# A change to a kernel

A Trainium2 kernel in raw Bass. Each change is traced through the code before it is run; then its result is given, and at the end why.

## The inputs

The reference program's inputs, by name, type and shape:

~~~text
L0_attn_a_hidden_states: float32 [2, 2048, 256]
L0_attn_a_Wq: float32 [256, 256]
L0_attn_a_Wk: float32 [256, 256]
L0_attn_a_Wv: float32 [256, 256]
L0_attn_a_Wc: float32 [256, 256]
L0_attn_a_terrace_mix: float32 [64]
L0_attn_a_index_decays: float32 [16, 64]
L0_attn_a_mega_decays: float32 [16]
L0_attn_b_w_gate: float32 [256, 4]
L0_attn_b_w_q: float32 [256, 128]
L0_attn_b_w_k: float32 [4, 256, 128]
L0_attn_b_w_v: float32 [4, 256, 256]
L0_attn_b_w_gk1: float32 [4, 256, 16]
L0_attn_b_w_gk2: float32 [4, 16, 128]
L0_attn_b_b_gk: float32 [4, 128]
L0_attn_b_w_ks: float32 [256, 128]
L0_attn_b_w_vs: float32 [256, 256]
L0_attn_b_w_gk1s: float32 [256, 16]
L0_attn_b_w_gk2s: float32 [16, 128]
L0_attn_b_b_gks: float32 [128]
L0_attn_b_w_g: float32 [256, 256]
L0_attn_b_w_o: float32 [256, 256]
L0_attn_b_norm_w: float32 [64]
L0_ffn_gate_w: float32 [16, 256]
L0_ffn_w_gate: float32 [16, 256, 128]
L0_ffn_w_up: float32 [16, 256, 128]
L0_ffn_w_down: float32 [16, 128, 256]
L0_ffn_ws_gate: float32 [256, 128]
L0_ffn_ws_up: float32 [256, 128]
L0_ffn_ws_down: float32 [128, 256]
~~~

## The kernel

This version passes the check below. Parts that the changes do not touch are left out, as marked.

~~~python
import numpy as np
import concourse.bass as bass
from concourse import mybir
from contextlib import ExitStack
F32 = mybir.dt.float32
BF16 = mybir.dt.bfloat16
U32 = mybir.dt.uint32
ALU = mybir.AluOpType
ACT = mybir.ActivationFunctionType
AX = mybir.AxisListType
ds = bass.ds
P = 128
B, L, D = 2, 2048, 256
T = B * L
KC = D // P
NT = L // P
LN_EPS = 1e-5
H, DH, SEG = 16, 16, 64
R = L // SEG
# ... lines 20 to 22 left out
CW = 512
EV = DH + 1
# ... lines 25 to 27 left out
SLOTS = 6
class Mem:
    def __init__(self, nc, ctx, tag):
        self.nc, self.ctx, self.tag = nc, ctx, tag
        self.sems = []
        ctx.callback(self.clear)
    def sb(self, name, shape, dt=F32):
        return self.ctx.enter_context(self.nc.sbuf_tensor(self.tag + name, shape, dt))
    def ps(self, name, shape, dt=F32):
        return self.ctx.enter_context(self.nc.psum_tensor(self.tag + name, shape, dt))
    def sem(self, name):
        self.sems.append(self.nc.alloc_semaphore(self.tag + name))
        return self.sems[-1]
    def clear(self):
        self.nc.clear_and_free_semaphores(self.sems)
# ... lines 43 to 48 left out
def make_identity(pool, ident, made):
    pool.memset(ident[:, :], 0.0).then_inc(made, 1)
    pool.wait_ge(made, 1)
    pool.affine_select(out=ident[:, :], in_=ident[:, :], compare_op=ALU.not_equal, fill=1.0, base=0,
# ... lines 53 to 59 stand in the diff
        W = G * P
        NS = T // W
# ... lines 62 to 81 stand in the diff
        p_k = [m.ps(f"k{j}", [P, 2, D]) for j in range(2)]
        tmix, dec = m.sb("tmix", [P, 1]), m.sb("dec", [P, H])
        lam, lam_raw = m.sb("lam", [R, H]), m.sb("lam_raw", [R, H])
        gap, gap_i = m.sb("gap", [R, R]), m.sb("gap_i", [R, R], mybir.dt.int32)
        cin, cmade, s_lam, cdone, cut, spread = (m.sem(k) for k in ("const_in", "const_made", "lam", "const_done", "cut", "spread"))
        w_in, made, ones_set = m.sem("w_in"), m.sem("made"), m.sem("ones_set")
        x_in = [m.sem(f"x_in{n}") for n in range(NS)]
        s_stat, s_var, s_varied, s_rstd, s_nb, s_hn = (m.sem(k) for k in ("stat", "var", "varied", "rstd", "nbias", "hn"))
        s_gate, s_T1 = m.sem("gate_exp"), m.sem("gate_sum")
        s_T, s_hT, s_qk, s_full = (m.sem(k) for k in ("T", "hT", "qk", "full"))
# ... lines 92 to 99 stand in the diff
        def _(sp):
            for n in range(NS):
                if n:
                    sp.dma_start(x_s[:, n, :, :], x[n * W:(n + 1) * W, :].rearrange("(t p) d -> p t d", p=P)
                                 ).then_inc(x_in[n], 16)
                else:
# ... lines 106 to 110 left out
                    sp.dma_start(lam_raw[:, :], mega_decays.to_broadcast([R, H])).then_inc(cin, 16)
# ... lines 112 to 114 left out
            for n in range(NS):
                b, st, u = n // NSB, n % NSB, n % 2
                if n == NSB + 1:
                    for v in range(2):
                        sp.wait_ge(stored[0][v], NSB // 2 * 6 * 16)
                    sp.wait_ge(tok_out[0], NSB * 16)
                    slot = 0
                    for lo, hi in Q_PARTS:
                        for p in range(lo, hi):
                            sp.dma_start(sq[slot * DH:(slot + 1) * DH, 0, :], q_parts[p, 0:DH, :]).then_inc(head_in, 16)
                            slot += 1
                if n == NSB + 2:
                    slot = 0
                    for p, reps in enumerate(K_REPS):
                        for _ in range(reps):
                            sp.dma_start(sk[slot * DH:(slot + 1) * DH, 0, :], k_parts[p, 0:DH, :]).then_inc(head_in, 16)
                            slot += 1
                    sp.dma_start(kh[:, 0, :], k_tok[0, :, :]).then_inc(head_in, 16)
                    sp.dma_start(vh[:, 0, :], v_tok[0, :, :]).then_inc(head_in, 16)
                    sp.dma_start(vs[0:SEG, 0, EV:NT * EV], v_tok[0, SEG:P, 0:(NT - 1) * EV]).then_inc(head_in, 16)
                    sp.dma_start(vs[SEG:P, 0, :], v_tok[0, 0:SEG, :]).then_inc(head_in, 16)
                for i, j in enumerate(ORDER):
# ... lines 137 to 149 stand in the diff
                        sp.dma_start(decay[j * R:(j + 1) * R, :, :], decay[0:R, :, :]).then_inc(spread, 16)
                if st % 2:
                    t0, t1 = (st - 1) * G, (st + 1) * G
# ... lines 153 to 167 stand in the diff
            pool.memset(ident[:, :], 0.0).then_inc(made, 1)
            pool.wait_ge(made, 2)
            pool.affine_select(out=ident[:, :], in_=ident[:, :], compare_op=ALU.not_equal, fill=1.0, base=0,
                               pattern=[[-1, P]], channel_multiplier=1).then_inc(made, 1)
            pool.memset(eid[:, :, :], 0.0).then_inc(cmade, 1)
# ... lines 173 to 187 left out
            pool.tensor_copy(identb[:, :], ident[:, :]).then_inc(made, 1)
            for z in range(2):
                ins = pool.tensor_copy(mask[:, z, :].rearrange("p (s c) -> p s c", s=2),
                                       mask32[:, :].unsqueeze(1).to_broadcast([P, 2, TW]))
            ins.then_inc(made, 1)
# ... lines 193 to 210 stand in the diff
                                       pattern=[[0, H], [1, R]], channel_multiplier=-1).then_inc(cut, 1)
            pool.wait_ge(g_p2, 2 * NS)
        @block.vector
        def _(dve):
# ... lines 215 to 240 left out
            nc.vector.reciprocal(tw[:, :], tw_1[:, :])
            for n in range(NS):
                u = n % 2
                if n >= 2:
# ... lines 245 to 270 stand in the diff
        def _(act):
            def normalise(n):
                act.wait_ge(s_nb, n + 1)
                if n:
                    act.wait_ge(s_T, n * KC)
                for t in range(G):
                    ins = nc.scalar.activation(hn[:, t, :], x_s[:, n, t, :], ACT.Identity, bias=nbias[:, n, t:t + 1],
                                               scale=rstd[:, n, t:t + 1])
                ins.then_inc(s_hn, 1)
            def keep_turned(n):
                for k in range(KC):
# ... lines 282 to 284 left out
                    nc.scalar.copy(hT[:, n % 2, k, :], p_T[k][:, :]).then_inc(s_hT, 1)
            def keep_full(n, i):
                j = ORDER[i]
                act.wait_ge(s_qk, 4 * n + i + 1)
# ... lines 289 to 307 stand in the diff
            nc.scalar.activation(tw_e[:, :], tmix[:, :], ACT.Exp, scale=-1.0).then_inc(s_gate, 1)
            for u in range(2):
                nc.scalar.activation(eid[u * SEG:(u + 1) * SEG, :, u], dec[u * SEG:(u + 1) * SEG, :],
# ... lines 311 to 314 left out
            for h in range(H):
                nc.scalar.activation(decay[0:R, h, :], gap[:, :], ACT.Exp, scale=lam[:, h:h + 1]).then_inc(cdone, 1)
# ... lines 317 to 330 left out
        def _(pe):
# ... lines 332 to 340 left out
            def dims(n, i):
# ... lines 342 to 344 left out
                for k in range(KC):
                    ins = nc.tensor.matmul(p_qk[v % 3][:, :], wqk_s[:, j // 2, k, j % 2 * P:(j % 2 + 1) * P],
                                           hT[:, n % 2, k, :], start=(k == 0), stop=(k == KC - 1))
                ins.then_inc(s_qk, 1)
            def values(n, i):
                if n or i:
                    pe.wait_ge(s_vv, 2 * n + i)
                for t in range(2):
                    at = (2 * i + t) * P
                    for k in range(KC):
                        ins = nc.tensor.matmul(p_v[:, t, :], hT[:, n % 2, k, at:at + P], wv_s[:, k, :], start=(k == 0),
                                               stop=(k == KC - 1))
                ins.then_inc(s_v, 1)
            def turn_keys(n, i):
                pe.wait_ge(s_full, 4 * n + 2)
                if n:
                    pe.wait_ge(s_kk, 2 * (n - 1) + i + 1)
                for t in range(2):
# ... lines 363 to 369 stand in the diff
            for n in range(NS):
                pe.wait_ge(s_hT, (n + 1) * KC)
                for i in range(4):
# ... lines 373 to 379 left out
CH = 1024
NQ = 4
KK = 3
# ... lines 383 to 391 stand in the diff
        NG = NHEAD * NQ
        PAD = R - 2
        NB = CH // P
# ... lines 395 to 398 left out
        def blocks(q):
            every = [(s, j, c0, w) for s, t in enumerate(QUADS[q]) for j, (c0, w) in enumerate(chunks(t))]
            small = [[b for b in every if b[3] == w] for w in sorted({b[3] for b in every if b[3] <= CW})]
# ... lines 402 to 408 stand in the diff
            return g // NQ * UH + first[g % NQ] + k
        def unit_end(g):
            return unit(g, 0) + 1 + len(units[g % NQ])
        e_at = [P * t * (t - 1) // 2 for t in range(NT)]
        kvo = m.sb("kvo", [P, NT, KVW])
        E = m.sb("E", [P, P * NT * (NT - 1) // 2 + 4 * P])
        Tt = m.sb("Tt", [P, NQ, NQ, TW])
        TTs = m.sb("TTs", [P, 2, NQ * P])
        mn, rs = m.sb("mn", [P, NQ, NQ, KK]), m.sb("rs", [P, NQ, NQ, KK])
        top, diff = m.sb("top", [P, 2, NQ]), m.sb("diff", [P, 2, NQ, KK])
        f, fr = m.sb("f", [P, NQ, NQ, KK]), m.sb("fr", [P, NQ, KK])
        half = m.sb("half", [P, NQ, P // 2])
# ... lines 421 to 427 left out
        S = [m.ps(f"S{j}", [P, CH]) for j in range(NS_B)]
        pcs = m.ps("pcs", [P, CW])
        M = m.ps("M", [P, CW])
        s_ready = m.sem("ready")
# ... lines 432 to 439 left out
        s_TT, s_TTs, s_O, s_invt, s_Y = m.sem("TT"), m.sem("TTs"), m.sem("OT"), m.sem("inv_t"), m.sem("Y")
        s_P, s_pc, s_pT, s_pTs = m.sem("pcs_mm"), m.sem("pcs_copy"), m.sem("pcsT_mm"), m.sem("pcsT_copy")
        s_kvo, s_KV, s_kvr, s_K2 = m.sem("kvo"), m.sem("KV"), m.sem("kvr"), m.sem("K2")
        s_own, kvc_in, s_keep = m.sem("own"), m.sem("kvc_in"), m.sem("keep")
# ... lines 444 to 447 left out
        def _(sp):
            def load_qk(n):
                u, slot = n % 2, 0
                for lo, hi in Q_PARTS:
                    for part in range(lo, hi):
                        sp.dma_start(sq[slot * DH:(slot + 1) * DH, u, :],
                                     q_parts[part, n * DH:(n + 1) * DH, :]).then_inc(qk_in[u], 16)
                        slot += 1
                slot = 0
                for part, reps in enumerate(K_REPS):
                    for _ in range(reps):
                        sp.dma_start(sk[slot * DH:(slot + 1) * DH, u, :],
                                     k_parts[part, n * DH:(n + 1) * DH, :]).then_inc(qk_in[u], 16)
                        slot += 1
            def load_kv(n):
                u = n % 2
                sp.dma_start(kh[:, u, :], k_tok[n, :, :]).then_inc(kv_in[u], 16)
                sp.dma_start(vh[:, u, :], v_tok[n, :, :]).then_inc(kv_in[u], 16)
                sp.dma_start(vs[0:SEG, u, EV:NT * EV], v_tok[n, SEG:P, 0:(NT - 1) * EV]).then_inc(kv_in[u], 16)
                sp.dma_start(vs[SEG:P, u, :], v_tok[n, 0:SEG, :]).then_inc(kv_in[u], 16)
            load_qk(1)
            load_kv(1)
# ... lines 470 to 475 stand in the diff
                    load_kv(n + 2)
                sp.wait_ge(s_kvn, n + 1)
                sp.dma_start(kv_dram[n, :, :, :].rearrange("d r e -> r d e"),
                             kvn[:, n % 2, :].rearrange("r (d e) -> r d e", d=DH)).then_inc(kv_out[n % 2], 16)
                if n == H + 1:
                    for u in range(2):
                        sp.wait_ge(kv_out[u], 16 * (n // 2 + 1))
                    sp.dma_start(kvc[:, :, :, :], kv_dram[0:H, :, :, :].rearrange("(j h) d r e -> (h d) j r e", j=KC)
                                 ).then_inc(kvc_in, 16)
                    sp.dma_start(q0[:, :, :], q_full[:, 0:4 * P].rearrange("(k p) t -> p k t", k=KC)).then_inc(ahead, 16)
                    sp.dma_start(x0[:, :, :], rows(x, 0, 4)).then_inc(ahead, 16)
                    sp.dma_start(wc_s[:, :, :], wc).then_inc(ahead, 16)
            sp.wait_ge(ahead, 48)
            for u in range(2):
                sp.wait_ge(kv_out[u], 16 * (NHEAD // 2))
# ... lines 491 to 498 stand in the diff
            def differences(g):
                pool.wait_ge(s_top, g + 1)
                pool.tensor_tensor(diff[:, g % 2, :, :], mn[:, g % NQ, :, :],
                                   top[:, g % 2, :].unsqueeze(2).to_broadcast([P, NQ, KK]), ALU.subtract
                                   ).then_inc(s_diff, 1)
            def totals(g):
# ... lines 505 to 507 left out
                pool.tensor_tensor(fr[:, :, :], f[:, q, :, :], rs[:, q, :, :], ALU.mult).then_inc(s_w, 1)
# ... lines 509 to 512 left out
            def shares(g):
# ... lines 514 to 521 left out
                pool.tensor_tensor(c2[:, g % 2, :, :, PAD:PAD + 2],
                                   fi[:, :, :].unsqueeze(3).to_broadcast([P, NQ, KK, 2]),
                                   eid[:, h, :].unsqueeze(1).unsqueeze(1).to_broadcast([P, NQ, KK, 2]),
                                   ALU.mult).then_inc(s_c2, 1)
            def diag_sums(g):
# ... lines 527 to 534 left out
                    pool.tensor_tensor(half[:, :, 0:w], half[:, :, 0:w], half[:, :, w:2 * w], ALU.add).then_inc(s_half, 1)
                    step += 1
                pool.wait_ge(s_half, step)
                pool.tensor_tensor(rs[:, g % NQ, :, 0], half[:, :, 0], half[:, :, 1], ALU.add).then_inc(s_ds, 1)
# ... lines 539 to 544 stand in the diff
                        pool.wait_ge(s_KV, n)
                k3 = kh[:, u, :].rearrange("p (t d) -> p t d", t=NT)
                v3 = vh[:, u, :].rearrange("p (t e) -> p t e", t=NT)
                for t in range(t0, t1):
                    ins = pool.tensor_tensor(kvo[:, t, 0:DH * DH].rearrange("p (d e) -> p d e", d=DH),
                                             k3[:, t, :].unsqueeze(2).to_broadcast([P, DH, DH]),
                                             v3[:, t, 0:DH].unsqueeze(1).to_broadcast([P, DH, DH]), ALU.mult)
                if t1 == NT:
# ... lines 553 to 570 left out
            pool.memset(own[:, :, :], 1.0).then_inc(s_own, 1)
# ... lines 572 to 588 left out
        def _(act):
            act.wait_ge(s_ready, 1)
# ... lines 591 to 614 left out
            def keep_pcs(n):
# ... lines 616 to 618 left out
                nc.scalar.copy(pcs_s[:, :], pcs[:, :]).then_inc(s_pc, 1)
            def keep_pcsT(n):
# ... lines 621 to 623 left out
                nc.scalar.copy(pcsT[:, :], M[:, :]).then_inc(s_pTs, 1)
            def keep_kvr(n):
# ... lines 626 to 628 left out
                nc.scalar.copy(kvr[:, :], M[:, 0:KVW]).then_inc(s_kvr, 1)
            window_exps(0)
            for k in range(1, 1 + len(units[0])):
                exps(0, k)
            for g in range(NG):
                n, q = divmod(g, NQ)
# ... lines 635 to 640 stand in the diff
                        if n and k == last and q == 0:
                            keep_pcs(n - 1)
                        if n and k == 4 and q == 1:
                            keep_pcsT(n - 1)
# ... lines 645 to 651 left out
        def _(dve):
            nc.vector.tensor_scalar(keep[:, :], tw[:, :], 1.0 / SCALE, -1.0 / SCALE, ALU.mult, ALU.add).then_inc(s_keep, 1)
            dve.wait_ge(s_ready, 1)
# ... lines 655 to 698 left out
            def normalise(n):
                u = n % 2
                dve.wait_ge(s_K2, n + 1)
                nc.vector.tensor_scalar(den[:, :], M[0:R, DH * DH:KVW], NOISE_EPS, None, ALU.add).then_inc(s_den, 1)
# ... lines 703 to 709 left out
            for k in range(1, 1 + len(units[0])):
                minima(0, k)
            tops(0)
            for g in range(NG):
# ... lines 714 to 721 left out
                window_minima(g + 1)
                for k in range(1, 1 + len(units[(g + 1) % NQ])):
                    minima(g + 1, k)
                    if k == 1:
# ... lines 726 to 732 stand in the diff
                tops(g + 1)
            dve.wait_ge(s_keep, 1)
            normalise(NHEAD - 1)
        @block.tensor
        def _(pe):
            def window(g):
# ... lines 739 to 744 left out
                for b in range(2):
                    for x in STRIPS:
                        nc.tensor.matmul(S[v % NS_B][x, b * CW:b * CW + 2 * TW], identb[:, x],
                                         mask[:, 1 if q == 0 and b == 0 else 0, :], start=True, stop=True)
# ... lines 749 to 790 left out
            def values(g):
# ... lines 792 to 795 left out
                if g == 0:
                    pe.wait_ge(s_ready, 3)
# ... lines 798 to 852 left out
            def decayed(n):
                pe.wait_ge(s_kvr, n + 1)
                pe.wait_ge(s_Y, min(n * NQ + NQ + 4, NG))
                nc.tensor.matmul(M[0:R, 0:KVW], decay[:, n % H, :], kvr[:, :], start=True, stop=True).then_inc(s_K2, 1)
# ... lines 857 to 862 left out
            def next_scores(g, k):
                if g + 1 < NG and k <= len(units[(g + 1) % NQ]):
                    scores(g + 1, k)
            for g in range(NG):
# ... lines 867 to 870 left out
                next_scores(g, 1)
                turned(g)
                next_scores(g, 2)
                sums_of(g - 1, 0, (0, 1))
                sums_of(g - 1, 2, (0,))
# ... lines 876 to 883 stand in the diff
                next_scores(g, 5)
                if n and q == 1:
                    turn_pcs(n - 1)
# ... lines 887 to 894 left out
def phase_merge(nc, x, q_full, Y, kvc, q0, x0, wc_s, kv_dram, own, state, keep, hx, K):
    with ExitStack() as ctx:
        m = Mem(nc, ctx, "mg_")
        G = 2
        W = G * P
# ... lines 900 to 902 left out
        ident = m.sb("ident", [P, P])
# ... lines 904 to 912 left out
        varied, half, rstd, shift, nbias = (m.sb(k, [P, NR]) for k in ("varied", "half", "rstd", "shift", "nbias"))
        s_stat, s_var, s_rstd, s_hn = (m.sem(k) for k in ("stat", "var", "rstd", "hn"))
        made, kv_in = m.sem("made"), m.sem("kv_in")
        q_in, x_in = ([m.sem(f"{k}{c}") for c in range(NS // 2)] for k in ("q_in", "x_in"))
        s_state, s_lin, s_y, s_T, s_yT, s_zmm, s_z = (m.sem(k) for k in ("state", "lin", "y", "T", "yT", "zmm", "z"))
# ... lines 918 to 934 left out
        def _(pool):
            pool.memset(ident[:, :], 0.0).then_inc(made, 1)
# ... lines 937 to 965 left out
        def _(act):
            for n in range(NS):
# ... lines 968 to 970 left out
                nc.scalar.copy(yT[:, n % 2, :, :], p_T[n % 2][:, :, :]).then_inc(s_yT, 1)
# ... lines 972 to 979 left out
        def _(dve):
# ... lines 981 to 995 left out
            def stats_of(k):
                dve.wait_ge(s_z, 2 * k + 2)
                for a in range(k * 4, (k + 1) * 4):
                    nc.vector.bn_stats(stats[:, a, :], Y[:, a, :]).then_inc(s_stat, 1)
# ... lines 1000 to 1055 left out
NE, MH, TOPK = 16, 128, 2
ROUTE_SCALE = 2.5
MIN_SUM = 1e-20
NTT = T // P
# ... lines 1060 to 1064 left out
def phase_moe(nc, acc, tw, gate, w_gu, w_down, xs, yb, memory_rows, x_out, tag, hx, K):
    with ExitStack() as ctx:
        m = Mem(nc, ctx, tag)
        I32 = mybir.dt.int32
        G = 4
        W = G * P
        NS = T // W
        NB = 6
# ... lines 1073 to 1078 left out
        ident = m.sb("ident", [P, P])
# ... lines 1080 to 1092 left out
        varied, half = m.sb("varied", [P, NTT]), m.sb("half", [P, NTT])
        hT = m.sb("hT", [P, 2, KC, W])
# ... lines 1095 to 1107 left out
        before, step_at = m.sb("before", [P, NE]), m.sb("step_at", [P, NE])
# ... lines 1109 to 1126 left out
        s_stat, s_var, s_rstd, s_hn = (m.sem(k) for k in ("stat", "var", "rstd", "hn"))
        s_T, s_hT, s_log, s_ex, s_chain = (m.sem(k) for k in ("T", "hT", "log", "ex", "chain"))
# ... lines 1129 to 1138 left out
        s_mix, stored, blanked, cleared = m.sem("mix"), m.sem("stored"), m.sem("blanked"), m.sem("cleared")
# ... lines 1140 to 1148 left out
        def _(sp):
# ... lines 1150 to 1185 left out
            sp.wait_ge(stored, NTS * 16)
# ... lines 1187 to 1242 left out
        def _(act):
# ... lines 1244 to 1254 left out
            for n in range(NS):
                u = n % 2
                for k in range(KC):
# ... lines 1258 to 1260 left out
                    nc.scalar.copy(hT[:, u, k, :], p_T[k][:, :]).then_inc(s_hT, 1)
# ... lines 1262 to 1275 left out
            for t in range(NTILE + 1):
                if t < NTILE:
# ... lines 1278 to 1280 left out
                    nc.scalar.copy(xT[:, t % 2, :, :].rearrange("p k t -> p (k t)"), p_T[t % 2][:, 0:D]).then_inc(s_xTs, 1)
# ... lines 1282 to 1286 left out
            for i in range(NTS if x_out is not None else 0):
                act.wait_ge(s_mix, (i + 1) * TG * TOPK)
                act.dma_start(rows(x_out, i * TG * P, TG), acc[:, i * TG:(i + 1) * TG, :]).then_inc(stored, 16)
        @block.vector
        def _(dve):
# ... lines 1292 to 1313 left out
            for n in range(NS):
                u = n % 2
                t0, t1 = n * G, (n + 1) * G
# ... lines 1317 to 1338 left out
                nc.vector.tensor_copy(hx[:, t0:t1, D + 1], idx_f[:, :, 1]).then_inc(s_e2, 1)
# ... lines 1340 to 1361 left out
                nc.vector.tensor_copy(slot[:, t0:t1, :], slot_f[:, :, :]).then_inc(s_slot, 1)
# ... lines 1363 to 1386 left out
            nc.vector.tensor_scalar(spread[:, 0, :], ident[:, :], pe_j[:, 0:1], None, ALU.mult).then_inc(s_spread, 1)
# ... lines 1388 to 1391 left out
            nc.vector.tensor_scalar(spread[:, 1, :], ident[:, :], row_j[:, 0:1], None, ALU.mult).then_inc(s_spread, 1)
# ... lines 1393 to 1433 left out
        def _(pe):
# ... lines 1435 to 1529 left out
            def turn_h(t):
# ... lines 1531 to 1533 left out
                nc.tensor.transpose(bank[2 + t % 2][:, 0:P], hd[:, t % 2, :], ident[:, :]).then_inc(s_hT2, 1)
# ... lines 1535 to 1557 left out
GH, GK, GV = 4, 32, 64
# ... lines 1559 to 1561 left out
def phase_route(nc, acc, tw_f, yb, w_gate, gx, hT_dram, tw_dram, weights, w_gk1t, w_gk2, w12):
    with ExitStack() as ctx:
        m = Mem(nc, ctx, "rt_")
        I32 = mybir.dt.int32
        G = 4
        W = G * P
        NS = T // W
        NB = 5
        SETS = ((0, 1), (1, 3), (3, 5), (5, NS))
        ident = m.sb("ident", [P, P])
# ... lines 1572 to 1575 left out
        half = m.sb("half", [P, NTT])
# ... lines 1577 to 1583 left out
        hT = m.sb("hT", [P, 2, KC, W])
# ... lines 1585 to 1610 left out
        def _(sp):
# ... lines 1612 to 1625 left out
            for n in range(NS):
                t0 = first_tile(n)
# ... lines 1628 to 1690 left out
        def _(act):
            act.wait_ge(made, 14)
            def front(n):
                t0 = first_tile(n)
# ... lines 1695 to 1699 left out
            def keep(n):
# ... lines 1701 to 1720 left out
        def _(dve):
            dve.wait_ge(made, 14)
            def stats_of(n):
                u, t0 = n % NB, first_tile(n)
# ... lines 1725 to 1745 left out
            for n in range(NS):
                t0, t1 = first_tile(n), first_tile(n) + G
# ... lines 1748 to 1867 left out
def phase_gla(nc, gx, hT_dram, wq, wk, wv, w12, bg, yb, o_dram, ident, later, won, wo, nw):
    with ExitStack() as ctx:
        m = Mem(nc, ctx, "gl_")
        U = 4
        UP = U * P
# ... lines 1873 to 1877 left out
        NSTATE = B * NM + B
        BLOCKS = (4, 8, 16, 32, 64)
        BASE, TOP = 0, len(BLOCKS) + 1
# ... lines 1881 to 1892 left out
        hT = m.sb("hT", [P, 2, KC, U, P])
# ... lines 1894 to 1896 left out
        X, Y = m.sb("X", [P, 2, TOP + 1, UP]), m.sb("Y", [P, 2, TOP + 1, UP])
# ... lines 1898 to 1904 left out
        state = m.sb("state", [P, NSTATE, GV])
        ysb = m.sb("ysb", [P, NY, 2, D])
        bd, hmask = m.sb("bd", [P, 2, 2, GH, GV]), m.sb("hmask", [P, GH, 1])
        S = m.ps("S", [P, GH, 512])
        O = m.ps("O", [P, 512])
        GB = [m.ps(f"GB{j}", [P, 512]) for j in range(3)]
        def part(lo, width):
# ... lines 1912 to 1928 left out
        def shared(a):
            return a % (B + 1) == B
        def own(a):
# ... lines 1932 to 2068 left out
        def _(act):
            def rows_T(a):
                if shared(a):
                    return
                for j in range(2):
                    act.wait_ge(s_T, 2 * own(a) + j + 1)
# ... lines 2075 to 2108 left out
            def carry(a, levels):
                z = a % 2
                for i in levels:
# ... lines 2112 to 2119 left out
                    x0 = X[:, z, l, :].rearrange("p (n r) -> p n r", r=2 * s)
                    x1 = X[:, z, l + 1, :].rearrange("p (n r) -> p n r", r=2 * s)
                    nc.scalar.copy(x1[:, :, 0:s], x0[:, :, 0:s]).then_inc(s_Xc, 1)
# ... lines 2123 to 2128 left out
            def keep_far(i, p):
# ... lines 2130 to 2132 left out
                nc.scalar.copy(A[0:BK, p, :, :, BK:P], far_at[0:BK, :, :, :]).then_inc(s_far, 1)
# ... lines 2134 to 2140 left out
            def keep_kE(i):
# ... lines 2142 to 2144 left out
                nc.scalar.copy(kE[:, :, :].rearrange("p u k -> p (u k)"), O[:, :]).then_inc(s_kE, 1)
            def keep_y(i, p):
# ... lines 2147 to 2153 left out
                nc.scalar.copy(ysb[:, q % NY, :, :].rearrange("p v n -> p (v n)"), O[:, :]).then_inc(s_y, 1)
# ... lines 2155 to 2190 left out
        def _(dve):
# ... lines 2192 to 2201 left out
            def decay_sums(a):
                dve.wait_ge(s_gate, 3 * a + 3)
                nc.vector.scalar_tensor_tensor(g[:, :], zb[:, :], 0.0, ln[:, :], ALU.min, ALU.subtract).then_inc(s_g, 1)
# ... lines 2205 to 2212 left out
            def block_sums(a):
# ... lines 2214 to 2216 left out
                nc.vector.tensor_tensor(r[:, :].rearrange("p (n r) -> p n r", r=4),
                                        c4[:, :, 3:4].to_broadcast([P, UP // 4, 4]), c4, ALU.subtract).then_inc(s_r, 1)
                dve.wait_ge(s_d, 3 * a + 2)
                nc.vector.scalar_tensor_tensor(d4[:, :, 3], g4[:, :, 3], FLOOR, d4[:, :, 2], ALU.max, ALU.add).then_inc(s_d, 1)
            def base(a):
# ... lines 2222 to 2233 left out
                nc.vector.tensor_tensor(Y[:, z, 0, :], GB[1][:, :], eN[:, :], ALU.mult).then_inc(s_base, 1)
                nc.vector.tensor_tensor(Y[:, z, 1, :], GB[1][:, :], eR[:, :], ALU.mult).then_inc(s_base, 1)
            def carry(a, levels):
                z = a % 2
                for i in levels:
# ... lines 2239 to 2251 left out
                    x0 = X[:, z, l, :].rearrange("p (n r) -> p n r", r=2 * s)
# ... lines 2253 to 2257 left out
            def place(p, s):
                l, n = MASKED.index(s), BK // (2 * s)
                mask = masks_b[:, l, :].bitcast(U32).rearrange("p (n r) -> p n r", r=2 * s)[:, :, s:2 * s]
# ... lines 2261 to 2317 left out
        def _(pe):
# ... lines 2319 to 2337 left out
            def gate(a):
                if shared(a):
                    pe.wait_ge(turned[a % 2], (a // (B + 1) // 2 + 1) * 64)
                else:
                    pe.wait_ge(s_hTe, 2 * own(a) + 2)
# ... lines 2343 to 2501 left out
def phase_final(nc, acc, hT_dram, o_dram, yb, ident, wg, won, tw, hT, hx):
    with ExitStack() as ctx:
        m = Mem(nc, ctx, "fn_")
        G = 4
        W = G * P
        NS = T // W
        NB = 3
        half = m.sb("half", [P, G * GH])
        stats, mv = m.sb("stats", [P, G, 6]), m.sb("mv", [P, G, 2])
        varied, rstd, shift, nbias = (m.sb(k, [P, G]) for k in ("varied", "rstd", "shift", "nbias"))
        s_stat, s_var, s_rstd, s_hn = (m.sem(k) for k in ("stat", "var", "rstd", "hn"))
        o = m.sb("o", [P, NB, G, D])
        yin = m.sb("yin", [P, NB, G, TOPK * D])
        sq, silu = m.sb("sq", [P, 2, G * D]), m.sb("silu", [P, 2, G * D])
# ... lines 2516 to 2523 left out
        s_g, s_silu, s_mix, s_sq, s_gated, s_inv, s_y = (
            m.sem(k) for k in ("g", "silu", "mix", "sq", "gated", "inv", "y"))
# ... lines 2526 to 2530 left out
        def _(sp):
            def load(n):
# ... lines 2533 to 2545 left out
                sp.dma_start(o[:, u, :, :], rows(o_dram, n * W, G)).then_inc(o_in[u], 16)
# ... lines 2547 to 2571 left out
        def _(act):
# ... lines 2573 to 2588 left out
            for n in range(NS):
                for k in range(KC):
# ... lines 2591 to 2593 left out
                    nc.scalar.copy(yT[:, k, :], p_T[:, k, :]).then_inc(s_yT, 1)
# ... lines 2595 to 2697 left out
def build(nc, a, ctx):
    def scratch(name, shape, dt=F32):
        return nc.dram_tensor(name, shape, dt).ap()
    q_parts, k_parts = scratch("q_parts", [3, B * D, L], BF16), scratch("k_parts", [3, B * D, L], BF16)
    q_full = scratch("q_full", [D, T])
    k_tok, v_tok = scratch("k_tok", [B * H, P, NT * DH]), scratch("v_tok", [B * H, P, NT * EV])
    kv_dram = scratch("kv_sums", [B * H, DH, R, DH])
    whole = ctx.enter_context
    Y = whole(nc.sbuf_tensor("stream", [P, B * NT, D], F32))
    tw = whole(nc.sbuf_tensor("stream_tw", [P, NTT, TOPK], F32))
    with ExitStack() as shared:
        gate_w = shared.enter_context(nc.sbuf_tensor("am_gate", [P, 1], F32))
        eid = shared.enter_context(nc.sbuf_tensor("am_eid", [P, H, 2], F32))
        decay = shared.enter_context(nc.sbuf_tensor("am_decay", [P, H, R], F32))
        sq = shared.enter_context(nc.sbuf_tensor("am_sq", [SLOTS * DH, 2, L], BF16))
        sk = shared.enter_context(nc.sbuf_tensor("am_sk", [SLOTS * DH, 2, L], BF16))
        kh = shared.enter_context(nc.sbuf_tensor("am_kh", [P, 2, NT * DH], F32))
        vh = shared.enter_context(nc.sbuf_tensor("am_vh", [P, 2, NT * EV], F32))
        vs = shared.enter_context(nc.sbuf_tensor("am_vs", [P, 2, NT * EV], F32))
# ... lines 2717 to 2733 stand in the diff
        hx = shared.enter_context(nc.sbuf_tensor("m1_rows", [P, NTT, XW], F32))
        phase_merge(nc, a["x"], q_full, Y, kvc, q0, x0, wc_s, kv_dram, own, state, keep, hx, 4)
        phase_moe(nc, Y, tw, a["f_gate"], a["f_wgu"], a["f_wd"], xs, yb, gx, None, "m1_", hx, 4)
    with ExitStack() as shared:
        def tile(name, shape):
            return shared.enter_context(nc.sbuf_tensor("ready_" + name, shape, F32))
        ident, wg, won = tile("ident", [P, P]), tile("wg", [P, KC, D]), tile("won", [P, KC, D])
        wo, nw = tile("wo", [P, KC, D]), tile("nw", [P, 1])
        tw_b, hT = tile("tw_b", [P, NTT, TOPK]), tile("hT", [P, 2, KC, 4 * P])
        with ExitStack() as kept:
            def early(name, shape):
                return kept.enter_context(nc.sbuf_tensor("ready_" + name, shape, F32))
# ... lines 2746 to 2758 left out
def kernel(**inputs):
# ... lines 2760 to 2765 left out
    def part(prefix):
# ... lines 2767 to 2803 left out
~~~

## The check

Each version is built for the chip and then run in the instruction-level simulator with its race detector on. The run must end, and the outputs must be finite and agree with the reference within bounds. A version can fail by a data race, a semaphore race, a deadlock, NaN or inf, wrong values, a read of memory that it has not written, or a refusal by the build. The simulator fills memory that was never written with NaN and refuses most reads of bytes that still belong to an earlier tile.

## Change 1, to the kernel above

~~~diff
--- before.py
+++ after.py
@@ -53,7 +53,7 @@
                        pattern=[[-1, P]], channel_multiplier=1).then_inc(made, 1)
 def phase_project(nc, x, wq, wk, wv, q_parts, k_parts, q_full, k_tok, v_tok, terrace_mix, index_decays, mega_decays,
                   tw, eid, decay, stream, sq, sk, kh, vh, vs,
-                  ident, identb, mask):
+                  ident, identb, mask, last_tok, last_parts):
     with ExitStack() as ctx:
         m = Mem(nc, ctx, "pj_")
         G = 4
@@ -62,20 +62,23 @@
         NSB = L // W
         ORDER = (2, 3, 0, 1)
         TW = SEG + P
+        vv, kk, part, full = [None] * 2, [None] * 2, [None] * 2, [None] * 2
+        vv[1], kk[1] = m.sb("vv1", [P, H, NT * EV]), m.sb("kk1", [P, H, NT * DH])
+        part[1] = m.sb("part1", [P, 4, 3, W], BF16)
         mask32 = m.sb("mask32", [P, TW])
         wqk_s = m.sb("wqk", [P, 2, KC, D])
         wv_s = m.sb("wv", [P, KC, D])
+        hn = m.sb("hn", [P, G, D])
+        full[1] = m.sb("full1", [P, 4, W])
+        full[0], part[0] = m.sb("full0", [P, 4, W]), m.sb("part0", [P, 4, 3, W], BF16)
+        vv[0], kk[0] = m.sb("vv0", [P, H, NT * EV]), m.sb("kk0", [P, H, NT * DH])
         x_s = stream[:, :, :].rearrange("p (n t) d -> p n t d", t=G)
         stats, mv = m.sb("stats", [P, NS, G, 6]), m.sb("mv", [P, NS, G, 2])
         varied, rstd, nbias = m.sb("varied", [P, NS, G]), m.sb("rstd", [P, NS, G]), m.sb("nbias", [P, NS, G])
         power = m.sb("power", [P, G])
         tw_e, tw_1 = m.sb("tw_e", [P, 1]), m.sb("tw_1", [P, 1])
-        hn = m.sb("hn", [P, G, D])
         hT = m.sb("hT", [P, 2, KC, W])
-        full = m.sb("full", [P, 2, 4, W])
-        part = m.sb("part", [P, 2, 4, 3, W], BF16)
         rest = m.sb("rest", [P, 2, 4, W])
-        kk, vv = m.sb("kk", [P, B, H, NT * DH]), m.sb("vv", [P, B, H, NT * EV])
         p_T = [m.ps(f"T{k}", [P, W]) for k in range(KC)]
         p_qk = [m.ps(f"qk{j}", [P, W]) for j in range(3)]
         p_v = m.ps("v", [P, 2, D])
@@ -92,8 +95,8 @@
         s_v, s_vv, s_kT, s_kk = (m.sem(k) for k in ("v", "vv", "kT", "kk"))
         s_c0, s_r, s_c1, s_p2 = (m.sem(k) for k in ("cast0", "rest", "cast1", "part2"))
         g_r, g_p2 = m.sem("pool_rest"), m.sem("pool_part2")
-        stored = [[m.sem(f"stored{b}{u}") for u in range(2)] for b in range(B)]
-        tok_out = [m.sem(f"tok_out{b}") for b in range(B)]
+        stored = [[m.sem(f"stored{b}{u}") if b + u < B else last_parts for u in range(2)] for b in range(B)]
+        tok_out = [m.sem("tok_out0"), last_tok]
         head_in, first_in = m.sem("head_in"), [m.sem(f"first_in{t}") for t in range(G)]
         block = ctx.enter_context(nc.Block())
         @block.sync
@@ -137,13 +140,13 @@
                     dst, half = (q_parts, k_parts)[j // 2], j % 2 * P
                     if j < 2:
                         sp.wait_ge(s_full, 4 * n + i + 1)
-                        sp.dma_start(q_full[half:half + P, n * W:(n + 1) * W], full[:, u, j, :]).then_inc(stored[b][u], 16)
+                        sp.dma_start(q_full[half:half + P, n * W:(n + 1) * W], full[u][:, j, :]).then_inc(stored[b][u], 16)
                         sp.wait_ge(g_p2, 2 * n + j + 1)
                         sp.wait_ge(s_c1, 4 * n + i + 1)
                     else:
                         sp.wait_ge(s_p2, 2 * n + j - 1)
                     sp.dma_start(dst[:, b * D + half:b * D + half + P, st * W:(st + 1) * W].rearrange("s p t -> p s t"),
-                                 part[:, u, j, :, :]).then_inc(stored[b][u], 16)
+                                 part[u][:, j, :, :]).then_inc(stored[b][u], 16)
                 if n == 2:
                     sp.wait_ge(cut, 1)
                     for j in range(1, P // R):
@@ -153,15 +156,14 @@
                     sp.wait_ge(s_vv, 2 * n + 2)
                     sp.wait_ge(s_kk, 2 * n + 2)
                     sp.dma_start(v_tok[b * H:(b + 1) * H, :, t0 * EV:t1 * EV].rearrange("h p n -> p h n"),
-                                 vv[:, b, :, t0 * EV:t1 * EV]).then_inc(tok_out[b], 16)
+                                 vv[b][:, :, t0 * EV:t1 * EV]).then_inc(tok_out[b], 16)
                     sp.dma_start(k_tok[b * H:(b + 1) * H, :, t0 * DH:t1 * DH].rearrange("h p n -> p h n"),
-                                 kk[:, b, :, t0 * DH:t1 * DH]).then_inc(tok_out[b], 16)
+                                 kk[b][:, :, t0 * DH:t1 * DH]).then_inc(tok_out[b], 16)
             sp.wait_ge(spread, 16 * (P // R - 1))
             sp.wait_ge(head_in, 16 * (2 * SLOTS + 4))
-            for b in range(B):
-                sp.wait_ge(tok_out[b], NSB * 16)
-                for u in range(2):
-                    sp.wait_ge(stored[b][u], NSB // 2 * 6 * 16)
+            sp.wait_ge(tok_out[0], NSB * 16)
+            for b, u in ((0, 0), (0, 1), (1, 0)):
+                sp.wait_ge(stored[b][u], NSB // 2 * 6 * 16)
         @block.gpsimd
         def _(pool):
             pool.memset(power[:, :], -0.5).then_inc(made, 1)
@@ -193,18 +195,19 @@
             pool.wait_ge(made, 8)
             pool.memset(mask[:, 1, 0:SEG], MASKED).then_inc(made, 1)
             pool.wait_ge(cmade, 2)
-            pool.memset(vv[:, :, :, :].rearrange("p b h (t e) -> p (b h) t e", e=EV)[:, :, :, DH:EV], 1.0
-                        ).then_inc(ones_set, 1)
+            for b in range(B):
+                ins = pool.memset(vv[b][:, :, :].rearrange("p h (t e) -> p h t e", e=EV)[:, :, :, DH:EV], 1.0)
+            ins.then_inc(ones_set, 1)
             for n in range(NS):
                 u = n % 2
                 for j in range(2):
                     pool.wait_ge(s_c0, 4 * n + j + 3)
-                    pool.tensor_tensor(rest[:, u, j, :], full[:, u, j, :], part[:, u, j, 0, :], ALU.subtract).then_inc(g_r, 1)
+                    pool.tensor_tensor(rest[:, u, j, :], full[u][:, j, :], part[u][:, j, 0, :], ALU.subtract).then_inc(g_r, 1)
                 if n + 2 < NS:
                     scale_of(n + 2)
                 for j in range(2):
                     pool.wait_ge(s_c1, 4 * n + j + 3)
-                    pool.tensor_tensor(part[:, u, j, 2, :], rest[:, u, j, :], part[:, u, j, 1, :], ALU.subtract).then_inc(g_p2, 1)
+                    pool.tensor_tensor(part[u][:, j, 2, :], rest[:, u, j, :], part[u][:, j, 1, :], ALU.subtract).then_inc(g_p2, 1)
                 if n == 0:
                     pool.wait_ge(cdone, 2 + H)
                     pool.affine_select(out=decay[0:R, :, :], in_=decay[0:R, :, :], compare_op=ALU.is_gt, fill=0.0, base=0,
@@ -245,26 +248,26 @@
                     dve.wait_ge(stored[(n - 2) // NSB][u], ((n - 2) % NSB // 2 + 1) * 6 * 16)
                 for i, j in ((0, 2), (1, 3)):
                     dve.wait_ge(s_full, 4 * n + i + 1)
-                    nc.vector.tensor_copy(part[:, u, j, 0, :], full[:, u, j, :]).then_inc(s_c0, 1)
+                    nc.vector.tensor_copy(part[u][:, j, 0, :], full[u][:, j, :]).then_inc(s_c0, 1)
                 for i, j in ((0, 2), (1, 3)):
                     dve.wait_ge(s_c0, 4 * n + i + 1)
-                    nc.vector.tensor_tensor(rest[:, u, j, :], full[:, u, j, :], part[:, u, j, 0, :], ALU.subtract
+                    nc.vector.tensor_tensor(rest[:, u, j, :], full[u][:, j, :], part[u][:, j, 0, :], ALU.subtract
                                             ).then_inc(s_r, 1)
                 for i, j in ((0, 2), (1, 3)):
                     dve.wait_ge(s_r, 2 * n + i + 1)
-                    nc.vector.tensor_copy(part[:, u, j, 1, :], rest[:, u, j, :]).then_inc(s_c1, 1)
+                    nc.vector.tensor_copy(part[u][:, j, 1, :], rest[:, u, j, :]).then_inc(s_c1, 1)
                 for i, j in ((2, 0), (3, 1)):
                     dve.wait_ge(s_full, 4 * n + i + 1)
-                    nc.vector.tensor_copy(part[:, u, j, 0, :], full[:, u, j, :]).then_inc(s_c0, 1)
+                    nc.vector.tensor_copy(part[u][:, j, 0, :], full[u][:, j, :]).then_inc(s_c0, 1)
                 for i, j in ((0, 2), (1, 3)):
                     dve.wait_ge(s_c1, 4 * n + i + 1)
-                    nc.vector.tensor_tensor(part[:, u, j, 2, :], rest[:, u, j, :], part[:, u, j, 1, :], ALU.subtract
+                    nc.vector.tensor_tensor(part[u][:, j, 2, :], rest[:, u, j, :], part[u][:, j, 1, :], ALU.subtract
                                             ).then_inc(s_p2, 1)
                 if n + 2 < NS:
                     stats_of(n + 2)
                 for i, j in ((2, 0), (3, 1)):
                     dve.wait_ge(g_r, 2 * n + j + 1)
-                    nc.vector.tensor_copy(part[:, u, j, 1, :], rest[:, u, j, :]).then_inc(s_c1, 1)
+                    nc.vector.tensor_copy(part[u][:, j, 1, :], rest[:, u, j, :]).then_inc(s_c1, 1)
                 if n + 2 < NS:
                     shift_of(n + 2)
         @block.scalar
@@ -289,19 +292,19 @@
                 if n >= 2 and i == 0:
                     act.wait_ge(stored[(n - 2) // NSB][n % 2], ((n - 2) % NSB // 2 + 1) * 6 * 16)
                     act.wait_ge(s_kT, 2 * (n - 2) + 2)
-                nc.scalar.activation(full[:, n % 2, j, :], p_qk[(4 * n + i) % 3][:, :], ACT.Copy,
+                nc.scalar.activation(full[n % 2][:, j, :], p_qk[(4 * n + i) % 3][:, :], ACT.Copy,
                                      scale=-SCALE if j < 2 else 1.0).then_inc(s_full, 1)
             def keep_v(n, i):
                 b, t0 = n // NSB, n % NSB * G + 2 * i
                 act.wait_ge(s_v, 2 * n + i + 1)
                 if n == 0 and i == 0:
                     act.wait_ge(ones_set, 1)
-                nc.scalar.copy(vv[:, b, :, :].rearrange("p h (t e) -> p t h e", e=EV)[:, t0:t0 + 2, :, 0:DH],
+                nc.scalar.copy(vv[b][:, :, :].rearrange("p h (t e) -> p t h e", e=EV)[:, t0:t0 + 2, :, 0:DH],
                                p_v[:, :, :].rearrange("p t (h e) -> p t h e", h=H)).then_inc(s_vv, 1)
             def keep_k(n, i):
                 b, t0 = n // NSB, n % NSB * G + 2 * i
                 act.wait_ge(s_kT, 2 * n + i + 1)
-                nc.scalar.copy(kk[:, b, :, :].rearrange("p h (t e) -> p t h e", e=DH)[:, t0:t0 + 2, :, :],
+                nc.scalar.copy(kk[b][:, :, :].rearrange("p h (t e) -> p t h e", e=DH)[:, t0:t0 + 2, :, :],
                                p_k[i][:, :, :].rearrange("p t (h e) -> p t h e", h=H)).then_inc(s_kk, 1)
             act.wait_ge(cin, 80)
             act.wait_ge(cmade, 2)
@@ -363,7 +366,7 @@
                     at = (2 * i + t) * P
                     for half in range(2):
                         ins = nc.tensor.transpose(p_k[i][:, t, half * P:(half + 1) * P],
-                                                  full[:, n % 2, 2 + half, at:at + P], ident[:, :])
+                                                  full[n % 2][:, 2 + half, at:at + P], ident[:, :])
                 ins.then_inc(s_kT, 1)
             turn(0)
             pe.wait_ge(w_in, 48)
@@ -383,9 +386,11 @@
 QUADS = [(i, 7 - i, 8 + i, NT - 1 - i) for i in range(NQ)]
 MISSING = 3.0e38
 def phase_attend(nc, q_parts, k_parts, k_tok, v_tok, tw, eid, decay, sq, sk, kh, vh, vs, ident, identb, mask, Y, kv_dram, x, q_full, wc, kvc,
-                 q0, x0, wc_s, own, state, keep):
+                 q0, x0, wc_s, own, state, keep, last_tok, last_parts):
     with ExitStack() as ctx:
         m = Mem(nc, ctx, "at_")
+        m.sems += [last_tok, last_parts]
+        LAST_TOK, LAST_PARTS = L // CW * 16, L // CW // 2 * 6 * 16
         TW = SEG + P
         KVW = DH * DH + 1
         NHEAD = B * H
@@ -402,7 +407,8 @@
             paired = [pair for pair in small if len(pair) == 2]
             alone = [[b] for b in every if not any(b in pair for pair in paired)]
             return alone + paired
-        units = [blocks(q) for q in range(NQ)]
+        ORDERS = ((0, 1, 3, 2), (4, 2, 1, 3, 0), (3, 2, 4, 1, 0), (1, 0, 2, 3))
+        units = [[blocks(q)[i] for i in ORDERS[q]] for q in range(NQ)]
         first = [sum(1 + len(u) for u in units[:q]) for q in range(NQ + 1)]
         UH = first[NQ]
         def unit(g, k):
@@ -470,6 +476,9 @@
             for n in range(NHEAD):
                 if n + 2 < NHEAD:
                     sp.wait_ge(s_S, (n + 1) * UH)
+                    if n + 2 == H:
+                        sp.wait_ge(last_parts, LAST_PARTS)
+                        sp.wait_ge(last_tok, LAST_TOK)
                     load_qk(n + 2)
                     sp.wait_ge(s_O, (n + 1) * NQ)
                     sp.wait_ge(s_kvo, n + 1)
@@ -491,8 +500,7 @@
         @block.gpsimd
         def _(pool):
             pool.memset(mn[:, :, :, :], MISSING)
-            pool.memset(rs[:, :, :, :], 0.0)
-            pool.memset(kvo[:, :, DH * DH:KVW], 1.0).then_inc(s_ready, 1)
+            pool.memset(rs[:, :, :, :], 0.0).then_inc(s_ready, 1)
             pool.memset(c2[:, :, :, :, :], 0.0).then_inc(s_ready, 1)
             pool.memset(vs[0:SEG, :, 0:EV], 0.0).then_inc(s_ready, 1)
             pool.wait_ge(s_ready, 3)
@@ -539,6 +547,11 @@
             def products(n, t0, t1):
                 u = n % 2
                 if t0 == 0:
+                    if n == 0:
+                        pool.wait_ge(last_parts, LAST_PARTS)
+                        pool.wait_ge(last_tok, LAST_TOK)
+                        pool.memset(kvo[:, :, DH * DH:KVW], 1.0).then_inc(s_ready, 1)
+                        pool.wait_ge(s_ready, 4)
                     if n:
                         pool.wait_ge(kv_in[u], (n // 2 + u) * KV_LOADS)
                     if n:
@@ -635,6 +648,8 @@
                 if g + 1 < NG:
                     window_exps(g + 1)
                     factors(g)
+                    if g == 0:
+                        act.wait_ge(last_parts, LAST_PARTS)
                     last = len(units[(g + 1) % NQ])
                     for k in range(1, 1 + last):
                         exps(g + 1, k)
@@ -726,7 +741,7 @@
                         keep_transposed(g)
                     if k == 3:
                         outputs(g)
-                    if k == 4:
+                    if k == len(units[(g + 1) % NQ]):
                         inverses(g)
                     if n and k == 4 and q == 3:
                         normalise(n - 1)
@@ -876,8 +891,8 @@
                 next_scores(g, 3)
                 values(g)
                 sums_of(g - 1, 1, (0, 1))
+                next_scores(g, 4)
                 sums_of(g - 1, 2, (1,))
-                next_scores(g, 4)
                 sums_of(g - 1, 3, (0,))
                 if n and q == 3:
                     decayed(n - 1)
@@ -2717,17 +2732,19 @@
         ident = shared.enter_context(nc.sbuf_tensor("am_ident", [P, P], F32))
         identb = shared.enter_context(nc.sbuf_tensor("am_identb", [P, P], BF16))
         mask = shared.enter_context(nc.sbuf_tensor("am_mask", [P, 2, 2 * (SEG + P)], BF16))
+        keep = shared.enter_context(nc.sbuf_tensor("am_keep", [P, 1], F32))
+        last_tok, last_parts = nc.alloc_semaphore("am_last_tok"), nc.alloc_semaphore("am_last_parts")
         phase_project(nc, a["x"], a["a_wq"], a["a_wk"], a["a_wv"], q_parts, k_parts, q_full, k_tok, v_tok, a["a_mix"],
-                      a["a_index_decays"], a["a_mega_decays"], gate_w, eid, decay, Y, sq, sk, kh, vh, vs, ident, identb, mask)
+                      a["a_index_decays"], a["a_mega_decays"], gate_w, eid, decay, Y, sq, sk, kh, vh, vs, ident, identb, mask, last_tok,
+                      last_parts)
         kvc = shared.enter_context(nc.sbuf_tensor("am_kvc", [P, KC, R, DH], F32))
         q0 = shared.enter_context(nc.sbuf_tensor("am_q0", [P, KC, 4 * P], F32))
         x0 = shared.enter_context(nc.sbuf_tensor("am_x0", [P, 4, D], F32))
         wc_s = shared.enter_context(nc.sbuf_tensor("am_wc", [P, KC, D], F32))
         own = shared.enter_context(nc.sbuf_tensor("am_own", [P, HH, DH], F32))
         state = shared.enter_context(nc.sbuf_tensor("am_state", [P, 2, KC, 2 * P // SEG, HH, DH], F32))
-        keep = shared.enter_context(nc.sbuf_tensor("am_keep", [P, 1], F32))
         phase_attend(nc, q_parts, k_parts, k_tok, v_tok, gate_w, eid, decay, sq, sk, kh, vh, vs, ident, identb, mask, Y,
-                     kv_dram, a["x"], q_full, a["a_wc"], kvc, q0, x0, wc_s, own, state, keep)
+                     kv_dram, a["x"], q_full, a["a_wc"], kvc, q0, x0, wc_s, own, state, keep, last_tok, last_parts)
         xs, yb = scratch("expert_rows", [HOME + P, XW]), scratch("expert_out", [T, TOPK * D])
         gx, hT_dram = scratch("memory_rows", [B * NM * CAP, XW]), scratch("hT", [KC, P, T])
         tw_dram, o_dram = scratch("memory_weights", [P, NTT * TOPK]), scratch("o_shared", [T, D])
~~~

### Trace

1. Diff in order.
 - phase_project takes `last_tok, last_parts`.
 - `vv`, `kk`, `part` and `full` become pairs. Half 1 of `vv`, `kk`, `part` is allocated first, then `mask32`, `wqk`, `wv`, `hn`, `full1`, then half 0.
 - `stored[1][1]` and `tok_out[1]` become the passed semaphores, and SP's closing waits drop those two.
 - Operands are renamed, and the ones memset is split in two.
 - attend adopts both semaphores and defines LAST_TOK and LAST_PARTS.
 - `units` is permuted.
 - SP waits at `n + 2 == H`.
 - The `kvo` memset moves into products(0), and `s_ready` moves to `rs`.
 - ACT waits before exps(1, ·).
 - `inverses` moves to the last unit.
 - PE issues scores 4 earlier.
 - `keep` is allocated earlier.

2. Counts. NS=8, NSB=4. `stored[1][1]` serves n=5 and n=7, six DMAs each: 2·6·16 = 192. LAST_PARTS = 2048//512//2·96 = 192. `tok_out[1]` gets two DMAs at st=1 and two at st=3: 64. LAST_TOK = 4·16 = 64. The expression `b + u < B` sends only (1,1) to `last_parts`. The n=7 waits of ACT and DVE use (7-2)=5: index [1][1], value (1//2+1)·96 = 96, which n=5 alone supplies, because n=7's stores need that later work first. Both constants agree.

3. Clearing. Neither semaphore is in project's `m.sems`, so project does not clear them while DMAs are in flight. attend clears them after SP's waits for 192 and 64 at n=14 and the other engines' waits in the same phase. No clear precedes a wait.

4. Renamed operands. The vv memset loop covers both halves, and the increment on the second follows the first on Pool's queue. ACT waits for `ones_set` before its first write of vv[0]; the first write to vv[1] comes later still. Each `full[u]` and `part[u]` is a per-parity tensor of the old slice's shape. The writers are unchanged: ACT writes full, DVE and Pool write part. These operands remain legal.

5. DRAM. q_parts, k_parts, k_tok and v_tok of batch 1 are first loaded at `n + 2 == H`, that is head 16, directly after waits for 192 and 64 on the same SP. The q_full load for q0 comes at n=H+1, later. Heads 0 and 1 are batch 0, whose stores are still awaited in project. The DRAM reads close.

6. `s_ready`. rs, c2 and vs give 1, 2, 3; products(0) gives 4 and waits for 4. ACT and DVE wait for 1, and PE's values waits for 3. The mn memset precedes rs on Pool. kvo's column of ones is now made before products(0) writes kvo, and its PE reader needs those products. No increment beyond Pool's is introduced.

7. What is still in flight when attend starts? DMAs reading vv1 and kk1 (last_tok), part1, and full1: the n=7 stores `full[u][:, j, :]` to q_full for j=0,1 increment last_parts, which SP no longer waits for in project. The Trainium skill's DMA page says the ordering a kernel author has is the completion semaphore. So every attend write over those bytes is to be checked for a wait for last_tok or last_parts first.

8. Addresses from the common base, in bytes per partition. Project: vv1 16·272·4 = 17408, so [0,17408). kk1 16384, to 33792. part1 4·3·512·2 = 12288, to 46080. mask32 768, to 46848. wqk 4096, to 50944. wv 2048, to 52992. hn 4096, to 57088. full1 8192, to 65280. full0 to 73472, part0 to 85760, vv0 to 103168, kk0 to 119552.

9. After project's stack is released: kvc 2·32·16·4 = 4096, q0 4096 to 8192, x0 4096 to 12288, wc 2048 to 14336. HH's line is left out. kvc packs "(h d)" into 128 partitions with DH=16, so eight heads; with HH=8 own is 512, to 14848, and state 2·2·4·8·16·4 = 8192, to 23040. Then kvo 16·257·4 = 16448, to 39488, and E 15872·4 = 63488, to 102976. Tt follows over kk0, which was waited for.

10. Who writes E before the ACT wait? The prologue runs `window_exps(0)` and `exps(0, k)` for every unit of quad 0, and `act.wait_ge(last_parts, LAST_PARTS)` stands only inside the g loop, before exps(1, ·). ACT's earlier wait in the print is `s_ready` 1, a Pool memset with no link to the DMAs.

11. Which E columns does quad 0 cover? QUADS[0] = (0, 7, 8, 15), `e_at[t] = P*t*(t-1)//2`. The four units fit widths t·P: 896, 1024, and 1024+896. t=7: elements 2688 to 3584, bytes 39488+10752 = 50240 to 53824, over wqk, wv and hn, which are dead. t=15: from element 13440, byte 93248, over vv0, waited for. t=8: elements 3584 to 4608, bytes 53824 to 57920.

12. Does t=8 stay below full1? full1 starts at 57088, so 832 bytes per partition, [57088, 57920), lie in `full1[:, 0, :]`. That slice is exactly what the n=7, j=0 q_full DMA reads. If chunks drop 64 columns of padding, the end is 57664 and 576 bytes still overlap. The body of exps is left out, but a positive offset in E moves t=8 further into full1. ACT writes what a DMA may still read, with no wait.

13. Quad 1 shows what the ACT wait does cover: t=1 lands at 39488 in part1 and t=9 at element 4608, byte 57920, in full1. Both follow the wait. Only the t=8 tail is uncovered.

14. Other early writers. kvo [23040,39488) over kk1 and part1 is written after products(0)'s two waits. `own`, at 14336 over vv1, is memset on Pool; whether products(0) is called before it is in left-out lines. `keep` sits outside the reused region, so DVE's unawaited write of it closes. mn begins at 119360 over kk0, already stored.

15. Reorderings. The ORDERS lengths 4, 5, 5, 4 match the units: quad 1 has 128, 768, 1024, 128, 1024, 768 with the two 128s paired, giving five. `inverses` fires once per g, since k reaches the unit count. At q==3 the count is 4 and it still precedes normalise. PE's earlier scores 4 waits on minima and exps of earlier units; the remaining waits are in left-out lines, and no cycle is shown.

16. Forecast: the waits moved into attend cover most reused bytes, but the quad 0, t=8 exponentials on ACT appear to overwrite up to 832 bytes of full1 per partition while the last q_full store has no ordered completion. That pair is unordered on every schedule, though it depends on the computed addresses and on HH=8. A data race is the likeliest first failure; a deadlock from the reordering is only possible.

Verdict before the run: it fails with a data race (chance of passing: 27 in 100).

### Result

The version failed with a data race.

~~~text
RaceCondition: Single-core race (core 0)
WRITE(at_E) without proper synchronization with prior op READ(pj_full1) that updates am_last_parts to 144, but this WRITE only waited on am_last_parts >= 96. The prior op is SDMA packets on HWDGE queue of SP (qSPDynamicHW) engines 0,1,2,3,4,5,6,7,8,9,10,11,12,13,14,15 (#88 on engine 0).
Prior Instruction I-209 :  SP DMACopy wait:S[pj_full]>=31 out=[dt.float32@q_full_set+3584:[[4096, 128], [1, 512]]] in=[dt.float32@pj_full1_set:[[2048, 128], [1, 512]]] queue=qSPDynamicHW mode=Copy oob_is_err=True cce_op=AluOpType.bypass single_packet=False ant_dge_precooked=True  update:S[am_last_parts]+=16
Current Instruction I-6150 : ACT Activation wait:S[at_minima]>=3 out=[dt.float32@at_E_set+3584:[[15872, 128], [1, 1024]], dt.float32@at_rs_set+7:[[48, 128], [1, 1]]] in=[dt.float32@at_S2_set:[[1024, 128], [1, 1024]], dt.float32@at_mn_set+7:[[48, 128], [1, 1]], -1, 0] func=ActivationFunctionType.Exp  update:S[at_E_done]++1
~~~

## Trying a fix

Steps 10 to 12 found it: I-6150 is quad 0's t=8 unit (E+3584, 1024 columns, S2), I-209 the q_full store from full1, raising am_last_parts to 144; ACT knew 96. ACT needs 192 before k=2. Pool's own memset over vv1 likewise needs last_tok (step 14).

~~~diff
--- before.py
+++ after.py
@@ -582,4 +582,5 @@
                     products(n - 1, 10, NT)
             products(NHEAD - 1, 5, NT)
+            pool.wait_ge(last_tok, LAST_TOK)
             pool.memset(own[:, :, :], 1.0).then_inc(s_own, 1)
             pool.wait_ge(s_own, 1)
@@ -643,4 +644,6 @@
             window_exps(0)
             for k in range(1, 1 + len(units[0])):
+                if k == 2:
+                    act.wait_ge(last_parts, LAST_PARTS)
                 exps(0, k)
             for g in range(NG):
@@ -649,6 +652,4 @@
                     window_exps(g + 1)
                     factors(g)
-                    if g == 0:
-                        act.wait_ge(last_parts, LAST_PARTS)
                     last = len(units[(g + 1) % NQ])
                     for k in range(1, 1 + last):
~~~

The count 192 needs every last_parts store, including the 144 one, and ACT takes it before unit 2, so t=8 and all later E writes follow. The t=7 unit ends at byte 53824, below full1. Both awaited counts are reached by DMAs already issued in project, so no new cycle arises. The remaining risk is a fault hidden by this one, in left-out code or in the reordered units. Chance of passing: 85 in 100.

The patched version passed the check.

The pass confirms that the `last_parts` wait before k=2 orders the `E` write after the store; it cures the fault in the simulator, and no chip ran the patched version. ACT's exponentials of prologue units 2 to 4 now start only after all the `last_parts` stores have landed. "Pool's own memset over vv1 likewise needs last_tok" does not hold: the first hunk's own context lines put that memset after `products(NHEAD - 1, 5, NT)`. The call for head 0 that waits for `last_parts` and `last_tok` stands earlier in Pool's stream, so the added wait repeats one that Pool has already made. No run tested that hunk alone.

## Why change 1 failed

The rule is on the Trainium skill's DMA page: only the full completion count says that a transfer is done, here 192, so 96 vouches for the n=5 stores alone. Before the change, SP's closing wait on `stored[1][1]` for `NSB // 2 * 6 * 16` held the phase open, so the reads of `full` by the stores that it counts had ended before attend wrote anything. On a chip the exponentials could reach `q_full`, so it is harmed too.

The trace in hindsight. Steps 10 to 12 decided it. The 1024 columns of the failing write settle step 12's doubt about 64 dropped columns.

One step is false in detail. Step 9 says "Tt follows over kk0": E ends at 102976 while vv0 ends at 103168, so Tt starts in the last 192 bytes of vv0, which is waited for as well.

Step 9's HH=8 was inferred from `(h d)` filling 128 partitions; the result fits it. Step 14's question about `own` is answered by the patch's context lines: Pool reaches that memset only after the last head's products, and so after the waits made for head 0. Step 15's deadlock doubt also rests on left-out lines; the patched version ran to its end with the reorderings in place.

To carry over. When a closing DMA wait is moved into the next phase, add up the byte ranges of both phases and check every write that is not ordered after such a wait, on any engine and prologue included, against each buffer an outstanding DMA still reads.
